# A change to a kernel

A Trainium2 kernel in raw Bass for eight cores. Each change is traced through the code before it is run; then its result is given, and at the end why.

## The inputs

From the reference program:

~~~python
kernel_name = 'mk_sandwich_d1_jaxref_2048_765626'
def setup_inputs(seed: int = 0):
    np.random.seed(seed)
    _w = jnp.asarray
    def _L0_attn_setup():
        import jax, jax.numpy as jnp
        import numpy as np
        D_MODEL = 2048
        N_HEADS = 16
        HEAD_DIM = D_MODEL // N_HEADS
        B, T = (2, 2048)
        key = jax.random.key(seed)
        ks = jax.random.split(key, 9)
        s = 0.02
        x = jax.random.normal(ks[0], (B, T, D_MODEL), dtype=jnp.float32)
        Wq = jax.random.normal(ks[1], (N_HEADS, D_MODEL, HEAD_DIM), dtype=jnp.float32) * s
        bq = jax.random.normal(ks[2], (N_HEADS, HEAD_DIM), dtype=jnp.float32) * s
        Wk = jax.random.normal(ks[3], (N_HEADS, D_MODEL, HEAD_DIM), dtype=jnp.float32) * s
        bk = jax.random.normal(ks[4], (N_HEADS, HEAD_DIM), dtype=jnp.float32) * s
        Wv = jax.random.normal(ks[5], (N_HEADS, D_MODEL, HEAD_DIM), dtype=jnp.float32) * s
        bv = jax.random.normal(ks[6], (N_HEADS, HEAD_DIM), dtype=jnp.float32) * s
        Wo = jax.random.normal(ks[7], (D_MODEL, D_MODEL), dtype=jnp.float32) * s
        bo = jax.random.normal(ks[8], (D_MODEL,), dtype=jnp.float32) * s
        return {'x': x, 'Wq': Wq, 'bq': bq, 'Wk': Wk, 'bk': bk, 'Wv': Wv, 'bv': bv, 'Wo': Wo, 'bo': bo}
    _L0_attn_in = _L0_attn_setup()
    def _L0_ffn_setup():
        import jax, jax.numpy as jnp
        import numpy as np
        EPS = 1e-07
        def per_token_quant_int8(x, eps=EPS):
            absmax = jnp.max(jnp.abs(x), axis=-1, keepdims=True)
            scale = jnp.maximum(absmax, eps) / 127.0
            q = jnp.clip(jnp.round(x / scale), -128, 127).astype(jnp.int8)
            return (q, scale)
        key = jax.random.key(seed)
        k1, k2, k3, k4 = jax.random.split(key, 4)
        B, S, IN, OUT = (4, 4096, 2048, 2048)
        x = jax.random.normal(k1, (B, S, IN), dtype=jnp.float32)
        weight = jax.random.randint(k2, (OUT, IN), -127, 128, dtype=jnp.int32).astype(jnp.int8)
        w_scale = jax.random.uniform(k3, (OUT, 1), dtype=jnp.float32) * 0.01 + 0.0001
        bias = jax.random.normal(k4, (OUT,), dtype=jnp.float32)
        return {'x': x, 'weight': weight, 'w_scale': w_scale, 'bias': bias}
    _L0_ffn_in = _L0_ffn_setup()
    _d = {
        "L0_attn_x": _L0_attn_in["x"],
        "L0_attn_Wq": _L0_attn_in["Wq"],
        "L0_attn_bq": _L0_attn_in["bq"],
        "L0_attn_Wk": _L0_attn_in["Wk"],
        "L0_attn_bk": _L0_attn_in["bk"],
        "L0_attn_Wv": _L0_attn_in["Wv"],
        "L0_attn_bv": _L0_attn_in["bv"],
        "L0_attn_Wo": _L0_attn_in["Wo"],
        "L0_attn_bo": _L0_attn_in["bo"],
        "L0_ffn_weight": _L0_ffn_in["weight"],
        "L0_ffn_w_scale": _L0_ffn_in["w_scale"],
        "L0_ffn_bias": _L0_ffn_in["bias"],
    }
    _x0 = _d["L0_attn_x"]
    _d["L0_attn_x"] = jax.random.normal(jax.random.fold_in(jax.random.key(seed), 1), (4, 4096, 2048), dtype=_x0.dtype)
    del _x0
    return _d
~~~

## The kernel

This version passes the check below. Parts that the changes do not touch are left out, as marked.

~~~python
import contextlib
import numpy as np
import ml_dtypes
import concourse.bass as bass
import concourse.mybir as mybir
from concourse.bass_utils import run_bass_kernel_spmd
F32 = mybir.dt.float32
BF16 = mybir.dt.bfloat16
I8 = mybir.dt.int8
ALU = mybir.AluOpType
AF = mybir.ActivationFunctionType
AX = mybir.AxisListType
LN_EPS = 1e-5
Q_EPS = 1e-7
ROUND = 12582912.0
T, C, H, D = 4096, 2048, 16, 128
NT = T // 128
KC = C // 128
NG = 4
SCALE = float(D) ** -0.5
LAG = 3
RP = 16
SB = 8
V2_AT = 10
class Plan:
    def __init__(self, tiles, chunks, queries, jobs, rounds):
        self.tiles, self.chunks, self.queries, self.jobs = tiles, chunks, queries, jobs
        self.rounds = rounds
        self.NK, self.NC = len(tiles), len(queries)
        self.q0 = queries[0][0]
        self.NQ = sum(n for _, n in queries)
        self.NJ = len(jobs)
        self.job_of = {job: j for j, job in enumerate(jobs)}
        self.last_k = max(j for j, (kind, _) in enumerate(jobs) if kind == "k")
        self.keys = []
# ... lines 36 to 38 left out
        self.steps = [(c, v) + k for c, ks in enumerate(self.keys) for v, k in enumerate(ks)]
        self.N = len(self.steps)
        self.first = [0]
        for ks in self.keys:
            self.first.append(self.first[-1] + len(ks))
        self.groups = [1 if len(ks) < 8 else 4 for ks in self.keys]
        self.masks = [0]
        for k in self.steps:
            self.masks.append(self.masks[-1] + k[4])
        self.ends = [v % SB == SB - 1 or v == len(self.keys[c]) - 1
                     for c, v, *_ in self.steps]
        self.batch = [sum(self.ends[:i]) for i in range(self.N)]
        self.NB = sum(self.ends)
        self.bounds = {}
        for j, (kind, c) in enumerate(jobs):
            if kind == "q":
                self.bounds[j] = ("q", c)
        for r, ks in enumerate(rounds):
            self.bounds[max(self.job_of[("k", c)] for c in ks)] = ("k", r)
        self.round_at = {c: (r, i) for r, ks in enumerate(rounds) for i, c in enumerate(ks)}
        self.done = [min(i for i in range(self.N) if self.filler(i + 1) >= 16 * j + 16)
                     for j in range(self.NJ)]
        self.comb_at = [self.first[c + 1] - 1 + LAG + 4 for c in range(self.NC)]
        taken = {x % self.N for x in self.comb_at}
        self.bound_at = {}
        for j in sorted(self.bounds):
            at = self.done[j] + 3
            while at % self.N in taken:
                at += 1
            taken.add(at % self.N)
            self.bound_at[at] = j
        order = []
        for t in range(self.NK):
# ... lines 72 to 90 left out
        self.misc = {use: n for n, use in enumerate(uses)}
        self.bound_order = [self.bounds[j][1] for j in sorted(self.bounds)
                            if self.bounds[j][0] == "q"]
    def filler(self, i):
        return min(16 * self.NJ, (16 * self.NJ * i + self.N - 3) // (self.N - 2))
    def bound_due(self, g):
        for h in (g // self.N + 1, g // self.N):
            i = g - (h - 1) * self.N
            if 1 <= h < H and i in self.bound_at:
                return h, self.bound_at[i]
        return None
    def comb_due(self, g):
        for h in (g // self.N, g // self.N - 1):
            i = g - h * self.N
            if 0 <= h < H and i in self.comb_at:
                return h, self.comb_at.index(i)
        return None
    def bounded_before(self, h, j):
        kind = self.jobs[j][0]
        before = [(g, i) for g in (h - 1, h) for i in self.bounds
                  if g >= 0 and self.bounds[i][0] == kind and (g, i) < (h, j)]
        return max(before) if before else None
    def xt(self, t, kc):
        a, n = next((a, n) for a, n in self.chunks if a <= t < a + n)
        return a * 128 * KC + kc * n * 128 + (t - a) * 128
    def frees(self, lo, hi):
        of = [j for j, (kind, c) in enumerate(self.jobs)
              for a, n in [(self.queries if kind == "q" else self.chunks)[c]]
              for x, m in self.chunks if x <= a < x + m
              if x * 128 * KC < hi and (x + m) * 128 * KC > lo]
        return max(of) if of else None
PLANS = [
    Plan(list(range(21)),
         [(0, 4), (4, 4), (8, 4), (12, 3), (15, 3), (18, 3)],
         [(0, 4), (4, 4), (8, 4), (12, 3), (15, 3), (18, 3)],
         [("q", 0), ("k", 5), ("k", 4), ("k", 3), ("q", 5), ("q", 4), ("q", 3),
          ("k", 0), ("k", 1), ("k", 2), ("q", 1), ("q", 2)],
         [[5, 4, 3], [0, 1, 2]]),
    Plan(list(range(20, 32)) + list(range(20)),
         [(4 * c, 4) for c in range(8)],
         [(1, 3), (4, 4), (8, 4)],
         [("q", 0), ("k", 7), ("k", 6), ("k", 5), ("k", 4), ("k", 3),
          ("k", 0), ("k", 1), ("k", 2), ("q", 1), ("q", 2)],
         [[7, 6, 5, 4], [3, 0, 1, 2]]),
]
NKM = max(p.NK for p in PLANS)
NQM = max(p.NQ for p in PLANS)
NCM = max(p.NC for p in PLANS)
KQ = max(p.NK + p.NQ for p in PLANS) * 128
SEMS = (["const_in", "cst", "wqk0", "wqk1"]
        + ["wv%d%d" % (s, k) for s in range(2) for k in range(4)] + ["bv%d" % g for g in range(NG)]
        + ["x_in%d" % i for i in range(3)]
        + ["bn_a", "ve_a", "sd_a", "rs_a", "nm_a", "ln_a", "tp_mm", "tp_ev"]
        + ["job_mm", "job_ev"] + ["vs%d" % i for i in range(4)] + ["vl0", "vl1"]
        + ["sq_ok", "misc_mm", "misc_rd", "kr_ok", "km_ok", "bt_ok", "pw_ok", "negb_ok"]
        + ["s_mm", "exp_ok", "mask_ok", "pv_mm", "den_mm", "hi_ok", "lo_ok", "rec_ok", "y_ev"]
        + ["ys%d" % i for i in range(4)]
        + ["wo%d" % i for i in range(4)] + ["w8%d" % i for i in range(4)]
        + ["cc_in", "bo_in", "bo_a", "bo_ok", "yj0", "yj1", "xc0", "xc1", "xc2"]
# ... lines 150 to 152 left out
class Seen:
    def __init__(self, eng, sems):
        self.eng, self.sems, self.top = eng, sems, {}
    def wait_ge(self, name, value):
        if value > self.top.get(name, 0):
            self.top[name] = value
            self.eng.wait_ge(self.sems[name], value)
def build_nc():
# ... lines 161 to 163 left out
    def dram(name, shape, dtype, kind=None):
        return (nc.dram_tensor(name, shape, dtype, kind=kind) if kind else
                nc.dram_tensor(name, shape, dtype)).ap()
# ... lines 167 to 177 left out
    masks_in = dram("masks_in", [128, 2 * 128], BF16, "ExternalInput")
# ... lines 179 to 182 left out
    with contextlib.ExitStack() as top:
        S = {k: top.enter_context(nc.semaphore(k)) for k in SEMS}
        base = 8448
        area = base + 2 * KC * T
        KB = 1024
        def at(name, shape, dtype, off):
            return nc.alloc_sbuf_tensor_at(name, shape, dtype, offset=off)
# ... lines 190 to 192 left out
        ident = at("ident", [128, 128], BF16, small)
# ... lines 194 to 220 left out
        A = area + 3 * KB
# ... lines 222 to 230 left out
        yT = at("yT", [128, 4, 512], BF16, A + 27 * KB)
# ... lines 232 to 234 left out
        lo = at("lo", [128, 512], BF16, A + 49 * KB)
        P = at("P", [128, RP, 512], BF16, A + 50 * KB)
        rb = at("rb", [128, 512], F32, A + 66 * KB)
        x1 = [at("x1_0", [128, C], F32, A), at("x1_1", [128, C], F32, A + 8 * KB),
              at("x1_2", [128, C], F32, A + 16 * KB)]
        wrk = at("wrk", [128, C], F32, A + 24 * KB)
        yj = at("yj", [128, 2, H, 128], BF16, A + 32 * KB)
# ... lines 242 to 244 left out
        qx = at("qx", [128, 2, KC, 128], BF16, A + 56 * KB)
        wsc = at("wsc", [128, C], F32, A + 68 * KB)
        fb = at("fb", [128, C], F32, A + 76 * KB)
        bof = at("bof", [128, C], F32, A)
        bhi = at("bhi", [128, C], BF16, A + 44 * KB)
        with nc.psum_tensor("tp", [128, 4, 1024], BF16) as tp:
            pass
        ps = top.enter_context(nc.psum_tensor("ps", [128, 8, 512], F32))
        S_BANK, Y_BANK, DEN, MISC, JOB = 0, 2, 4, 5, 6
        def xt_cols(pl, t0, n, kc):
            o = pl.xt(t0, kc)
            return xT[:, o:o + n * 128]
        def xt_half(pl, t, u):
            n = (pl.xt(t, 1) - pl.xt(t, 0)) // 128
            o = pl.xt(t, 8 * u)
            first = next(a for a, m in pl.chunks if a <= t < a + m)
            o -= (t - first) * 128
            return xT[:, o:o + 8 * n * 128].rearrange("p (k n) -> p k n", n=n * 128)[
                :, :, (t - first) * 128:(t - first) * 128 + 128]
        def k_cols(pl, h, a, n):
            return kq[h % 2][:, a * 128:(a + n) * 128]
        def q_cols(pl, h, a, n):
            o = (pl.NK + a - pl.q0) * 128
            return kq[h % 2][:, o:o + n * 128]
        def wo_cols(n, kc):
            o = (7 - n) * KC * 512 + kc * 512
            return xT[:, o:o + 512]
        def w8_cols(n, kc):
            o = (3 - n) * KC * 512 + kc * 512
            return xT[:, o:o + 512]
        def tile_order(pl):
            order = [("o", 0)]
            for j in range(1, pl.NQ):
                order += [("o", j), ("f", j - 1)]
            return order + [("f", pl.NQ - 1)]
        def sync_program(sp, pl):
            w = Seen(sp, S)
            NK, NQ, N = pl.NK, pl.NQ, pl.N
            def load_x(t):
                if t >= 3:
                    w.wait_ge("ln_a", t - 2)
                sp.dma_start(out=xin[:, t % 3, :], in_=x_seq[t * 128:(t + 1) * 128, :]
                             ).then_inc(S["x_in%d" % (t % 3)], 16)
            def store_v(g, t):
                n = pl.v_no[(g, t)]
                w.wait_ge("job_ev", pl.job_no[("v", g, t)] + 1)
                sp.dma_start(out=v_g[g, t * 128:(t + 1) * 128, :], in_=vst[:, n % 4, :]
                             ).then_inc(S["vs%d" % (n % 4)], 16)
            def load_bv(g):
                sp.dma_start(out=bvb[:, g * 512:(g + 1) * 512], in_=bv_b[:, g * 512:(g + 1) * 512]
                             ).then_inc(S["bv%d" % g], 16)
            load_x(0)
            sp.dma_start(out=ident[:, :], in_=masks_in[:, 0:128]).then_inc(S["const_in"], 16)
            load_x(1)
            load_bv(0)
            load_x(2)
            sp.dma_start(out=tri[:, :], in_=masks_in[:, 128:256]).then_inc(S["const_in"], 16)
            sp.dma_start(out=bqk[:, :], in_=bqk_cols).then_inc(S["const_in"], 16)
            load_x(3)
            for t in range(NK):
# ... lines 305 to 319 left out
            for h in range(H):
                if h >= 1 and h + 1 < H:
                    load_v(sp, w, pl, h + 1)
                if h == H - 1:
                    w.wait_ge("job_mm", pl.kq_end[H - 1])
                    sp.dma_start(out=wsc[:, :], in_=wsc_b).then_inc(S["cc_in"], 16)
                    sp.dma_start(out=fb[:, :], in_=fbias_b).then_inc(S["cc_in"], 16)
                    w.wait_ge("pv_mm", (H - 1) * N)
                    sp.dma_start(out=bof[0:1, :], in_=bo_row).then_inc(S["bo_in"], 16)
                    sp.dma_start(out=bof[32:33, :], in_=bo_row).then_inc(S["bo_in"], 16)
                for c, (a, m) in enumerate(pl.queries):
                    n = h * pl.NC + c
                    w.wait_ge("y_ev", n + 1)
                    sp.dma_start(
                        out=yt_h[a - pl.q0:a - pl.q0 + m, :, h, :].rearrange("t d q -> d t q"),
                        in_=yT[:, n % 4, 0:m * 128].rearrange("d (t q) -> d t q", q=128)
                        ).then_inc(S["ys%d" % (n % 4)], 16)
            def load_y(j):
                if j >= 2:
                    w.wait_ge("o_mm", 4 * (j - 1))
                for i in range(4):
                    w.wait_ge("ys%d" % i, 16 * len(range(i, H * pl.NC, 4)))
                sp.dma_start(out=yj[:, j % 2, :, :], in_=yt_h[j, :, :, :]
                             ).then_inc(S["yj%d" % (j % 2)], 16)
            def load_xc(j):
                if j >= 3:
                    w.wait_ge("out%d" % (j % 3), 16 * (j // 3))
                if j == 0:
                    w.wait_ge("bo_ok", 1)
                t = pl.q0 + j
                sp.dma_start(out=x1[j % 3][:, :], in_=x_seq[t * 128:(t + 1) * 128, :]
                             ).then_inc(S["xc%d" % (j % 3)], 16)
            load_y(0)
            load_y(1)
            w.wait_ge("y_ev", H * pl.NC)
            load_xc(0)
            load_xc(1)
# ... lines 357 to 370 left out
            for i in range(3):
                w.wait_ge("out%d" % i, 16 * len(range(i, NQ, 3)))
        def load_v(sp, w, pl, h):
            g, p = h // 4, h % 2
            last = max(pl.v_no[(g, t)] for t in range(pl.NK))
            for i in range(4):
                w.wait_ge("vs%d" % i, 16 * len(range(i, last + 1, 4)))
            if h < 2:
                w.wait_ge("job_mm", pl.v_end[2])
            else:
                w.wait_ge("pv_mm", (h - 1) * pl.N)
            sp.dma_start(out=v_sb[p][:, 0:pl.NK, :],
                         in_=v_g[g, 0:pl.NK * 128, (h % 4) * 128:(h % 4) * 128 + 128]
                         .rearrange("(t p) d -> p t d", p=128)).then_inc(S["vl%d" % p], 16)
        def store_out(sp, w, j):
            w.wait_ge("res_ok", j + 1)
            sp.dma_start(out=out_t[j * 128:(j + 1) * 128, :], in_=x1[j % 3][:, :]
                         ).then_inc(S["out%d" % (j % 3)], 16)
        def gpsimd_program(g, pl):
            w = Seen(g, S)
            NC, N = pl.NC, pl.N
            def load_wv(grp, k):
                s = grp % 2
                g.dma_start(out=wv[s][:, 4 * k:4 * k + 4, :],
                            in_=wv_p[grp, :, k * 2048:(k + 1) * 2048]
                            ).then_inc(S["wv%d%d" % (s, k)], 16)
            def load_wqk(h):
                p = 0 if h == 0 else (h - 1) % 2
                if h == 1:
                    w.wait_ge("job_mm", pl.kq_end[0])
                if h == 2:
                    w.wait_ge("job_ev", pl.v_end[3])
                    for i in range(4):
                        w.wait_ge("vs%d" % i, 16 * len(range(i, NG * pl.NK, 4)))
                if h >= 3:
                    w.wait_ge("job_mm", pl.kq_end[h - 2])
                g.dma_start(out=wqk[p][:, 0, :, :], in_=wq_p[h, :, :]).then_inc(S["wqk%d" % p], 16)
                g.dma_start(out=wqk[p][:, 1, :, :], in_=wk_p[h, :, :]).then_inc(S["wqk%d" % p], 16)
# ... lines 409 to 467 left out
        def tensor_program(pe, pl):
            w = Seen(pe, S)
            NK, NQ, NJ, NC, N = pl.NK, pl.NQ, pl.NJ, pl.NC, pl.N
            def transposes(t):
                w.wait_ge("ln_a", t + 1)
                for u in (2 * t, 2 * t + 1):
                    if u >= 4:
                        w.wait_ge("tp_ev", u - 3)
                    for k in range(8):
                        kc = (u % 2) * 8 + k
                        mm = pe.transpose(tp[:, u % 4, k * 128:(k + 1) * 128],
                                          xln[:, t % 2, kc * 128:(kc + 1) * 128], ident[:, :])
                    mm.then_inc(S["tp_mm"], 1)
            def open_job(job):
                if job >= 2:
                    w.wait_ge("job_ev", job - 1)
                return JOB + job % 2
            def v_job(grp, t):
                b = open_job(pl.job_no[("v", grp, t)])
                w.wait_ge("tp_ev", 2 * t + 2)
                for kc in range(KC):
                    w.wait_ge("wv%d%d" % (grp % 2, kc // 4), 16 * (grp // 2 + 1))
                    mm = pe.matmul(ps[:, b, :], xt_cols(pl, t, 1, kc), wv[grp % 2][:, kc, :],
                                   start=(kc == 0), stop=(kc == KC - 1))
                mm.then_inc(S["job_mm"], 1)
            def kq_matmul(h, m):
                j, kc = m // 16, m % 16
                kind, c = pl.jobs[j]
                a, n = (pl.queries if kind == "q" else pl.chunks)[c]
                p = 0 if h == 0 else (h - 1) % 2
                job = pl.job_no[("kq", h, j)]
                if kc == 0:
                    open_job(job)
                    w.wait_ge("wqk%d" % p, 32 * ((h + 1) // 2 + 1 if p == 0 else h // 2))
                mm = pe.matmul(ps[:, JOB + job % 2, 0:n * 128],
                               wqk[p][:, 0 if kind == "q" else 1, kc, :],
                               xt_cols(pl, a, n, kc), start=(kc == 0), stop=(kc == 15))
                if kc == 15:
                    mm.then_inc(S["job_mm"], 1)
            def open_misc(*use):
                if pl.misc[use] >= 1:
                    w.wait_ge("misc_rd", pl.misc[use])
            def bound_sums(h, j):
                kind, i = pl.bounds[j]
                w.wait_ge("sq_ok", h * NJ + j + 1)
                open_misc("bound", h, j)
                if kind == "q":
# ... lines 515 to 524 left out
            def scores(s):
                h, i = s // N, s % N
                c, v, kt, q0, _ = pl.steps[i]
                a, n = pl.queries[c]
                if v == 0:
                    j = max(pl.job_of[("q", c)], pl.last_k)
                    w.wait_ge("job_ev", pl.job_no[("kq", h, j)] + 1)
                if s >= 2:
                    w.wait_ge("exp_ok", s - 1)
                pe.matmul(ps[:, S_BANK + s % 2, q0 * 128:n * 128], k_cols(pl, h, kt, 1),
                          q_cols(pl, h, a + q0, n - q0), start=True, stop=True
                          ).then_inc(S["s_mm"], 1)
            def values(s):
                h, i = s // N, s % N
# ... lines 539 to 541 left out
                if masked:
                    w.wait_ge("mask_ok", h * pl.masks[N] + pl.masks[i + 1])
                else:
                    w.wait_ge("exp_ok", s + 1)
                if v == 0:
                    w.wait_ge("vl%d" % (h % 2), 16 * (h // 2 + 1))
                    if n >= 2:
                        w.wait_ge("y_ev", n - 1)
                pe.matmul(ps[:, Y_BANK + n % 2, q0 * 128:m], v_sb[h % 2][:, kt, :],
                          P[:, s % RP, q0 * 128:m], start=(v == 0),
                          stop=(v == len(pl.keys[c]) - 1)).then_inc(S["pv_mm"], 1)
            def sums(s):
                h, i = s // N, s % N
                c, v = pl.steps[i][:2]
                m = 128 * pl.queries[c][1]
                n, gr = h * NC + c, pl.groups[c]
                if v < SB and n >= 1:
                    w.wait_ge("lo_ok", n)
                for u in range(v - v % SB, v + 1):
                    q0, q = pl.keys[c][u][1], u % gr
                    mm = pe.matmul(ps[32 * q:32 * q + 32, DEN, q0 * 128:m], ones[:, 0:32],
                                   P[:, (s - v + u) % RP, q0 * 128:m],
                                   start=(u < gr), stop=(u >= len(pl.keys[c]) - gr))
                mm.then_inc(S["den_mm"], 1)
            def combine(h, c):
                sel = sel1 if pl.groups[c] == 1 else sel4
                m = 128 * pl.queries[c][1]
                w.wait_ge("lo_ok", h * NC + c + 1)
                open_misc("comb", h, c)
                pe.matmul(ps[:, MISC, 0:m], sel[:, :], hi[:, 0:m], start=True, stop=False)
                pe.matmul(ps[:, MISC, 0:m], sel[:, :], lo[:, 0:m], start=False, stop=True
                          ).then_inc(S["misc_mm"], 1)
            w.wait_ge("const_in", 48)
            transposes(0)
            for t in range(NK):
                if t + 1 < NK:
# ... lines 578 to 581 left out
            for t in range(V2_AT):
                v_job(1, t)
            w.wait_ge("cst", 1)
            for j in range(NJ):
                for kc in range(KC):
# ... lines 587 to 594 left out
            for s in range(H * N + LAG + 5):
                h, i = s // N, s % N
                if s < H * N:
                    scores(s)
                    if h + 1 < H:
                        for m in range(pl.filler(i), pl.filler(i + 1)):
                            kq_matmul(h + 1, m)
                if pl.comb_due(s):
                    combine(*pl.comb_due(s))
# ... lines 604 to 606 left out
                if 0 <= u < H * N:
                    values(u)
                    if pl.ends[u % N]:
                        sums(u)
            w.wait_ge("bo_ok", 1)
            for kind, j in tile_order(pl):
                if kind == "o":
# ... lines 614 to 619 left out
                    if j == 0:
                        w.wait_ge("y_ev", H * NC)
                    for n in range(4):
                        w.wait_ge("wo%d" % n, 64)
# ... lines 624 to 641 left out
        def scalar_program(a, pl):
            w = Seen(a, S)
            NK, NQ, NC, N = pl.NK, pl.NQ, pl.NC, pl.N
# ... lines 645 to 658 left out
                    a.activation(xt_half(pl, t, u % 2),
                                 tp[:, u % 4, :].rearrange("p (k n) -> p k n", n=128), AF.Copy
                                 ).then_inc(S["tp_ev"], 1)
            for s in range(H * N):
                h, i = s // N, s % N
                c, v, _, q0, _ = pl.steps[i]
                m = 128 * pl.queries[c][1]
                if v == 0:
                    w.wait_ge("negb_ok", h * NC + pl.bound_order.index(c) + 1)
                w.wait_ge("s_mm", s + 1)
                if s < RP:
                    for r in range(4):
                        w.wait_ge("vs%d" % r, 16 * len(range(r, NG * NK, 4)))
                else:
                    r = s - RP
                    w.wait_ge("pv_mm", r + 1)
                    w.wait_ge("den_mm", (r // N) * pl.NB + pl.batch[r % N] + 1)
                k = (h % 2) * NC + c
                a.activation(P[:, s % RP, q0 * 128:m], ps[:, S_BANK + s % 2, q0 * 128:m],
                             AF.Exp, bias=negb[:, k:k + 1], scale=SCALE).then_inc(S["exp_ok"], 1)
            def deviation(i):
                w.wait_ge("ve_c", i + 1)
                if i >= 1:
                    w.wait_ge("rs_c", i)
                a.activation(c_sd[:, :], c_ve[:, :], AF.Sqrt).then_inc(S["sd_c"], 1)
            def quantize(j):
                w.wait_ge("rc_ok", j + 1)
                a.activation(wrk[:, :], wrk[:, :], AF.Identity, bias=rnd[:, :],
                             scale=d_rc[:, j % 2:j % 2 + 1]).then_inc(S["qt_ok"], 1)
            def last_norm(j, i):
                deviation(i)
                w.wait_ge("nm_c", i + 1)
                w.wait_ge("fb_ok", j + 1)
                a.activation(fo[:, :], fo[:, :], AF.Identity, bias=c_nm[:, i % 4:i % 4 + 1],
                             scale=c_rs[:, i % 4:i % 4 + 1]).then_inc(S["ln4"], 1)
# ... lines 694 to 718 left out
        def vector_program(v, pl):
            w = Seen(v, S)
            NK, NQ, NJ, NC, N = pl.NK, pl.NQ, pl.NJ, pl.NC, pl.N
# ... lines 722 to 757 left out
            def x_stats(t):
                w.wait_ge("x_in%d" % (t % 3), 16 * (t // 3 + 1))
                if t >= 1:
                    w.wait_ge("nm_a", t)
                if t >= 4:
                    w.wait_ge("ln_a", t - 3)
                norm_of(xin[:, t % 3, :], t, "a")
            def v_out(grp, t):
                n, job = pl.v_no[(grp, t)], pl.job_no[("v", grp, t)]
                w.wait_ge("job_mm", job + 1)
                w.wait_ge("bv%d" % grp, 16)
                if n >= 4:
                    w.wait_ge("vs%d" % (n % 4), 16 * (n // 4))
                v.tensor_tensor(vst[:, n % 4, :], ps[:, JOB + job % 2, :],
                                bvb[:, grp * 512:(grp + 1) * 512], ALU.add
                                ).then_inc(S["job_ev"], 1)
# ... lines 774 to 790 left out
            def bound_max(h, j):
                kind, i = pl.bounds[j]
                use = pl.misc[("bound", h, j)]
                w.wait_ge("misc_mm", use + 1)
                if kind == "q":
                    m = 128 * pl.queries[i][1]
                    n = h * NC + pl.bound_order.index(i)
                    if n >= NC:
                        w.wait_ge("bt_ok", n - NC + 1)
                    v.tensor_reduce(qm[:, i:i + 1], ps[:, MISC, 0:m], AX.X, ALU.max
                                    ).then_inc(S["misc_rd"], 1)
                    return
                m = 128 * pl.chunks[pl.rounds[i][0]][1]
                v.tensor_reduce(kr[:, i:i + 1], ps[:, MISC, 0:m], AX.X, ALU.max
                                ).then_inc(S["misc_rd"], 1)
                if i == 0:
                    return
                w.wait_ge("misc_rd", use + 1)
                v.tensor_tensor(km1[:, :], kr[:, 0:1], kr[:, 1:2], ALU.max).then_inc(S["kr_ok"], 1)
                w.wait_ge("kr_ok", 3 * h + 1)
                for q in range(4):
                    last = v.tensor_copy(kq4[0:32, q:q + 1], km1[32 * q:32 * q + 32, :])
                last.then_inc(S["kr_ok"], 1)
                w.wait_ge("kr_ok", 3 * h + 2)
                v.tensor_reduce(kq4[32:64, 0:1], kq4[0:32, :], AX.X, ALU.max
                                ).then_inc(S["kr_ok"], 1)
                w.wait_ge("kr_ok", 3 * h + 3)
                if h >= 2:
                    w.wait_ge("bt_ok", (h - 1) * NC)
                for q in range(4):
                    v.tensor_copy(km[32 * q:32 * q + 32, h % 2:h % 2 + 1], kq4[32:64, 0:1]
                                  ).then_inc(S["km_ok"], 1)
            def mask(s):
                h, i = s // N, s % N
                _, _, _, q0, masked = pl.steps[i]
                if not masked:
                    return
                w.wait_ge("exp_ok", s + 1)
                blk = P[:, s % RP, q0 * 128:q0 * 128 + 128]
                v.tensor_tensor(blk, blk, tri[:, :], ALU.mult).then_inc(S["mask_ok"], 1)
            def split_sums(h, c):
                n, r, m = h * NC + c, 32 * pl.groups[c], 128 * pl.queries[c][1]
                w.wait_ge("den_mm", h * pl.NB + pl.batch[pl.first[c + 1] - 1] + 1)
                if n >= 1:
                    w.wait_ge("misc_mm", pl.misc[("comb", (n - 1) // NC, (n - 1) % NC)] + 1)
                v.tensor_copy(hi[0:r, 0:m], ps[0:r, DEN, 0:m]).then_inc(S["hi_ok"], 1)
                w.wait_ge("hi_ok", n + 1)
                v.tensor_tensor(lo[0:r, 0:m], ps[0:r, DEN, 0:m], hi[0:r, 0:m], ALU.subtract
                                ).then_inc(S["lo_ok"], 1)
            def invert(h, c, part):
                n, m = h * NC + c, 128 * pl.queries[c][1]
                use = pl.misc[("comb", h, c)]
                if part == 0:
                    w.wait_ge("misc_mm", use + 1)
                    if n >= 1:
                        w.wait_ge("y_ev", n)
                    v.reciprocal(rb[:, 0:m // 2], ps[:, MISC, 0:m // 2]).then_inc(S["rec_ok"], 1)
                    return
                v.reciprocal(rb[:, m // 2:m], ps[:, MISC, m // 2:m]).then_inc(S["misc_rd"], 1)
                w.wait_ge("rec_ok", n + 1)
                w.wait_ge("misc_rd", use + 1)
                w.wait_ge("pv_mm", h * N + pl.first[c + 1])
                if n >= 4:
                    w.wait_ge("ys%d" % (n % 4), 16 * (n // 4))
                v.tensor_tensor(yT[:, n % 4, 0:m], ps[:, Y_BANK + n % 2, 0:m], rb[:, 0:m], ALU.mult
                                ).then_inc(S["y_ev"], 1)
            def split_bias():
                w.wait_ge("bo_in", 32)
                w.wait_ge("sq_ok", H * NJ)
                w.wait_ge("s_mm", (H - 1) * N)
                w.wait_ge("misc_mm", max(n for use, n in pl.misc.items()
                                         if use[:2] == ("bound", H - 1)) + 1)
                v.memset(bohl[:, :], 0.0).then_inc(S["bo_a"], 1)
                v.tensor_copy(bhi[32:33, :], bof[32:33, :]).then_inc(S["bo_a"], 1)
                w.wait_ge("bo_a", 4)
                v.tensor_copy(bohl[0:1, :], bof[0:1, :])
                v.tensor_tensor(bohl[32:33, :], bof[32:33, :], bhi[32:33, :], ALU.subtract
                                ).then_inc(S["bo_ok"], 1)
            for t in range(3):
                x_stats(t)
# ... lines 871 to 873 left out
                    x_stats(t + 3)
                if t >= V2_AT:
                    v_out(1, t)
            w.wait_ge("const_in", 48)
            w.wait_ge("ln_a", NK)
            w.wait_ge("tp_mm", 2 * NK)
            v.memset(hi[:, :], 0.0)
            v.memset(lo[:, :], 0.0)
# ... lines 882 to 892 left out
            for i in range(4):
                w.wait_ge("vs%d" % i, 16 * len(range(i, NG * NK, 4)))
            for s in range(H * N + LAG + 8):
                if 1 <= s <= H * N:
# ... lines 897 to 905 left out
                    invert(*pl.comb_due(s - 2), 1)
                if s >= 1 and pl.bound_due(s - 1):
                    bound_max(*pl.bound_due(s - 1))
                if pl.comb_due(s + 3):
                    split_sums(*pl.comb_due(s + 3))
                if s == (H - 1) * N + 40:
                    split_bias()
            def quant_scale(j):
                w.wait_ge("ln3", j + 1)
                v.tensor_reduce(d_am[:, :], wrk[:, :], AX.X, ALU.max, apply_absolute_value=True
                                ).then_inc(S["am_ok"], 1)
                w.wait_ge("am_ok", j + 1)
                v.tensor_scalar(insc[:, j:j + 1], d_am[:, :], Q_EPS, r127[:, :], ALU.max,
                                ALU.mult).then_inc(S["sc_ok"], 1)
                w.wait_ge("sc_ok", j + 1)
                v.reciprocal(d_rc[:, j % 2:j % 2 + 1], insc[:, j:j + 1]).then_inc(S["rc_ok"], 1)
            def quant_out(j):
                w.wait_ge("qt_ok", j + 1)
                if j >= 1:
                    w.wait_ge("qx%d" % ((j - 1) % 2), 16 * ((j - 1) // 2 + 1))
                v.tensor_scalar(qn[:, :], wrk[:, :], ROUND, None, ALU.subtract
                                ).then_inc(S["qn_ok"], 1)
            def f_out(j, n):
                w.wait_ge("f_mm", 4 * j + n + 1)
                if j >= 1 and n == 0:
                    w.wait_ge("res_ok", j)
                v.scalar_tensor_tensor(fo[:, n * 512:(n + 1) * 512], ps[:, 4 + n, :],
                                       insc[:, j:j + 1], wsc[:, n * 512:(n + 1) * 512],
                                       ALU.mult, ALU.mult).then_inc(S["f_ev"], 1)
            def finish(j, i):
                w.wait_ge("fb_ok", j + 1)
                w.wait_ge("nm_c", i)
                norm_of(fo[:, :], i, "c")
                w.wait_ge("ln4", j + 1)
                v.tensor_tensor(x1[j % 3][:, :], fo[:, :], x1[j % 3][:, :], ALU.add
                                ).then_inc(S["res_ok"], 1)
            w.wait_ge("y_ev", H * NC)
            w.wait_ge("cc_in", 32)
            w.wait_ge("exp_ok", H * N)
            w.wait_ge("pv_mm", H * N)
            w.wait_ge("den_mm", H * pl.NB)
            i = 0
            for j in range(NQ + 1):
# ... lines 949 to 980 left out
        def sync(sp):
            even = sp.value_load(place) == 0
            with sp.If(even):
                sync_program(sp, PLANS[0])
            with sp.Else():
                sync_program(sp, PLANS[1])
        def gpsimd(g):
            even = g.value_load(place) == 0
            with g.If(even):
                gpsimd_program(g, PLANS[0])
            with g.Else():
                gpsimd_program(g, PLANS[1])
        def tensor(pe):
            even = pe.value_load(place) == 0
            with pe.If(even):
                tensor_program(pe, PLANS[0])
            with pe.Else():
                tensor_program(pe, PLANS[1])
        def scalar(a):
            even = a.value_load(place) == 0
            with a.If(even):
                scalar_program(a, PLANS[0])
            with a.Else():
                scalar_program(a, PLANS[1])
        def vector(v):
            even = v.value_load(place) == 0
            with v.If(even):
                vector_program(v, PLANS[0])
            with v.Else():
                vector_program(v, PLANS[1])
# ... lines 1011 to 1017 left out
def make_in_maps(x, Wq, bq, Wk, bk, Wv, bv, Wo, bo, w8, w_scale, fbias):
    bf = ml_dtypes.bfloat16
    B = x.shape[0]
    def per_head(w):
        return np.ascontiguousarray(
            w.reshape(H, KC, 128, D).transpose(0, 2, 1, 3).reshape(H, 128, C))
    def per_group(w):
        return np.ascontiguousarray(
            w.reshape(KC, 128, 4, 512).transpose(2, 1, 0, 3).reshape(4, 128, KC * 512))
# ... lines 1027 to 1038 left out
    for core in range(2 * B):
# ... lines 1040 to 1050 left out
def assemble_out(results, B):
    out = np.empty((B, T, C), np.float32)
    for core in range(2 * B):
        b, h = divmod(core, 2)
        pl = PLANS[h]
        o = np.asarray(results[core]["out"])
        for j in range(pl.NQ):
            t = pl.tiles[pl.q0 + j]
            out[b, t * 128:(t + 1) * 128, :] = o[j * 128:(j + 1) * 128, :]
    return out
_NC_CACHE = {}
def kernel(L0_attn_x, L0_attn_Wq, L0_attn_bq, L0_attn_Wk, L0_attn_bk,
# ... lines 1063 to 1065 left out
    B = x.shape[0]
# ... lines 1067 to 1079 left out
~~~

## The check

Each version is built for the chip and then run in the instruction-level simulator with its race detector on. The run must end, and the outputs must be finite and agree with the reference within bounds. A version can fail by a data race, a semaphore race, a deadlock, NaN or inf, wrong values, a read of memory that it has not written, or a refusal by the build. The simulator fills memory that was never written with NaN and refuses most reads of bytes that still belong to an earlier tile.

## Change 1, to the kernel above

~~~diff
--- before.py
+++ after.py
@@ -20,12 +20,12 @@
 SCALE = float(D) ** -0.5
 LAG = 3
 RP = 16
-SB = 8
+SB = 10
 V2_AT = 10
 class Plan:
-    def __init__(self, tiles, chunks, queries, jobs, rounds):
+    def __init__(self, tiles, chunks, queries, jobs, rounds, copies):
         self.tiles, self.chunks, self.queries, self.jobs = tiles, chunks, queries, jobs
-        self.rounds = rounds
+        self.rounds, self.copies = rounds, copies
         self.NK, self.NC = len(tiles), len(queries)
         self.q0 = queries[0][0]
         self.NQ = sum(n for _, n in queries)
@@ -41,13 +41,17 @@
         self.first = [0]
         for ks in self.keys:
             self.first.append(self.first[-1] + len(ks))
-        self.groups = [1 if len(ks) < 8 else 4 for ks in self.keys]
+        self.groups = [1 if ks[1][1] else 4 for ks in self.keys]
         self.masks = [0]
         for k in self.steps:
             self.masks.append(self.masks[-1] + k[4])
-        self.ends = [v % SB == SB - 1 or v == len(self.keys[c]) - 1
-                     for c, v, *_ in self.steps]
-        self.batch = [sum(self.ends[:i]) for i in range(self.N)]
+        self.batch, self.begin, self.ends = [], [], []
+        for ks in self.keys:
+            size = -(-len(ks) // -(-len(ks) // SB))
+            for v in range(len(ks)):
+                self.batch.append(sum(self.ends))
+                self.begin.append(v - v % size)
+                self.ends.append(v % size == size - 1 or v == len(ks) - 1)
         self.NB = sum(self.ends)
         self.bounds = {}
         for j, (kind, c) in enumerate(jobs):
@@ -56,16 +60,31 @@
         for r, ks in enumerate(rounds):
             self.bounds[max(self.job_of[("k", c)] for c in ks)] = ("k", r)
         self.round_at = {c: (r, i) for r, ks in enumerate(rounds) for i, c in enumerate(ks)}
-        self.done = [min(i for i in range(self.N) if self.filler(i + 1) >= 16 * j + 16)
+        cost = [1 + 2 * (queries if kind == "q" else chunks)[c][1]
+                for kind, c in jobs for _ in range(KC)]
+        room = [8 + queries[c][1] - q0 for c, _, _, q0, _ in self.steps[:-2]]
+        self.filler = [0]
+        for i in range(1, self.N + 1):
+            due, m = sum(cost) * sum(room[:i]), self.filler[-1]
+            while m < len(cost) and sum(cost[:m + 1]) * sum(room) <= due:
+                m += 1
+            self.filler.append(m)
+        self.done = [min(i for i in range(self.N) if self.filler[i + 1] >= 16 * j + 16)
                      for j in range(self.NJ)]
-        self.comb_at = [self.first[c + 1] - 1 + LAG + 4 for c in range(self.NC)]
-        taken = {x % self.N for x in self.comb_at}
+        self.split_at, self.comb_at = [], []
+        last = LAG + 6
+        for c in range(self.NC):
+            end = self.first[c + 1] - 1
+            self.split_at.append(max(end + LAG + 1, last + 1))
+            self.comb_at.append(max(self.split_at[-1] + 3, last + 5))
+            last = self.comb_at[-1]
+        taken = {(x + d) % self.N for x in self.comb_at for d in (-2, -1, 0, 1, 2, 3)}
         self.bound_at = {}
         for j in sorted(self.bounds):
             at = self.done[j] + 3
             while at % self.N in taken:
                 at += 1
-            taken.add(at % self.N)
+            taken |= {at % self.N, (at + 1) % self.N}
             self.bound_at[at] = j
         order = []
         for t in range(self.NK):
@@ -91,8 +110,6 @@
         self.misc = {use: n for n, use in enumerate(uses)}
         self.bound_order = [self.bounds[j][1] for j in sorted(self.bounds)
                             if self.bounds[j][0] == "q"]
-    def filler(self, i):
-        return min(16 * self.NJ, (16 * self.NJ * i + self.N - 3) // (self.N - 2))
     def bound_due(self, g):
         for h in (g // self.N + 1, g // self.N):
             i = g - (h - 1) * self.N
@@ -104,6 +121,18 @@
             i = g - h * self.N
             if 0 <= h < H and i in self.comb_at:
                 return h, self.comb_at.index(i)
+        return None
+    def split_due(self, g):
+        for h in (g // self.N, g // self.N - 1):
+            i = g - h * self.N
+            if 0 <= h < H and i in self.split_at:
+                return h, self.split_at.index(i)
+        return None
+    def copy_due(self, g):
+        for h in (g // self.N, g // self.N - 1):
+            i = g - h * self.N - LAG
+            if self.copies and 0 <= h < H and i in self.first[1:]:
+                return h, self.first.index(i) - 1
         return None
     def bounded_before(self, h, j):
         kind = self.jobs[j][0]
@@ -119,31 +148,30 @@
               for x, m in self.chunks if x <= a < x + m
               if x * 128 * KC < hi and (x + m) * 128 * KC > lo]
         return max(of) if of else None
+EVEN = [(0, 3), (3, 3), (6, 3), (9, 4), (13, 4), (17, 4)]
 PLANS = [
-    Plan(list(range(21)),
-         [(0, 4), (4, 4), (8, 4), (12, 3), (15, 3), (18, 3)],
-         [(0, 4), (4, 4), (8, 4), (12, 3), (15, 3), (18, 3)],
+    Plan(list(range(21)), EVEN, EVEN,
          [("q", 0), ("k", 5), ("k", 4), ("k", 3), ("q", 5), ("q", 4), ("q", 3),
           ("k", 0), ("k", 1), ("k", 2), ("q", 1), ("q", 2)],
-         [[5, 4, 3], [0, 1, 2]]),
+         [[5, 4, 3], [0, 1, 2]], True),
     Plan(list(range(20, 32)) + list(range(20)),
          [(4 * c, 4) for c in range(8)],
          [(1, 3), (4, 4), (8, 4)],
          [("q", 0), ("k", 7), ("k", 6), ("k", 5), ("k", 4), ("k", 3),
           ("k", 0), ("k", 1), ("k", 2), ("q", 1), ("q", 2)],
-         [[7, 6, 5, 4], [3, 0, 1, 2]]),
+         [[7, 6, 5, 4], [3, 0, 1, 2]], False),
 ]
 NKM = max(p.NK for p in PLANS)
 NQM = max(p.NQ for p in PLANS)
 NCM = max(p.NC for p in PLANS)
 KQ = max(p.NK + p.NQ for p in PLANS) * 128
-SEMS = (["const_in", "cst", "wqk0", "wqk1"]
+SEMS = (["id_in", "const_in", "cst", "wqk0", "wqk1"]
         + ["wv%d%d" % (s, k) for s in range(2) for k in range(4)] + ["bv%d" % g for g in range(NG)]
         + ["x_in%d" % i for i in range(3)]
         + ["bn_a", "ve_a", "sd_a", "rs_a", "nm_a", "ln_a", "tp_mm", "tp_ev"]
         + ["job_mm", "job_ev"] + ["vs%d" % i for i in range(4)] + ["vl0", "vl1"]
         + ["sq_ok", "misc_mm", "misc_rd", "kr_ok", "km_ok", "bt_ok", "pw_ok", "negb_ok"]
-        + ["s_mm", "exp_ok", "mask_ok", "pv_mm", "den_mm", "hi_ok", "lo_ok", "rec_ok", "y_ev"]
+        + ["s_mm", "exp_ok", "mask_ok", "pv_mm", "den_mm", "hi_ok", "lo_ok", "rec_ok", "yc_ok", "y_ev"]
         + ["ys%d" % i for i in range(4)]
         + ["wo%d" % i for i in range(4)] + ["w8%d" % i for i in range(4)]
         + ["cc_in", "bo_in", "bo_a", "bo_ok", "yj0", "yj1", "xc0", "xc1", "xc2"]
@@ -235,6 +263,8 @@
         lo = at("lo", [128, 512], BF16, A + 49 * KB)
         P = at("P", [128, RP, 512], BF16, A + 50 * KB)
         rb = at("rb", [128, 512], F32, A + 66 * KB)
+        even = PLANS[0].NK * 256
+        ysb = [at("ysb%d" % p, [128, 512], F32, A + 8 * KB * p + even) for p in range(2)]
         x1 = [at("x1_0", [128, C], F32, A), at("x1_1", [128, C], F32, A + 8 * KB),
               at("x1_2", [128, C], F32, A + 16 * KB)]
         wrk = at("wrk", [128, C], F32, A + 24 * KB)
@@ -245,7 +275,7 @@
         qx = at("qx", [128, 2, KC, 128], BF16, A + 56 * KB)
         wsc = at("wsc", [128, C], F32, A + 68 * KB)
         fb = at("fb", [128, C], F32, A + 76 * KB)
-        bof = at("bof", [128, C], F32, A)
+        bof = at("bof", [128, C], F32, A + 32 * KB)
         bhi = at("bhi", [128, C], BF16, A + 44 * KB)
         with nc.psum_tensor("tp", [128, 4, 1024], BF16) as tp:
             pass
@@ -294,7 +324,7 @@
                 sp.dma_start(out=bvb[:, g * 512:(g + 1) * 512], in_=bv_b[:, g * 512:(g + 1) * 512]
                              ).then_inc(S["bv%d" % g], 16)
             load_x(0)
-            sp.dma_start(out=ident[:, :], in_=masks_in[:, 0:128]).then_inc(S["const_in"], 16)
+            sp.dma_start(out=ident[:, :], in_=masks_in[:, 0:128]).then_inc(S["id_in"], 16)
             load_x(1)
             load_bv(0)
             load_x(2)
@@ -324,7 +354,7 @@
                     w.wait_ge("job_mm", pl.kq_end[H - 1])
                     sp.dma_start(out=wsc[:, :], in_=wsc_b).then_inc(S["cc_in"], 16)
                     sp.dma_start(out=fb[:, :], in_=fbias_b).then_inc(S["cc_in"], 16)
-                    w.wait_ge("pv_mm", (H - 1) * N)
+                    w.wait_ge("s_mm", (H - 1) * N)
                     sp.dma_start(out=bof[0:1, :], in_=bo_row).then_inc(S["bo_in"], 16)
                     sp.dma_start(out=bof[32:33, :], in_=bo_row).then_inc(S["bo_in"], 16)
                 for c, (a, m) in enumerate(pl.queries):
@@ -344,11 +374,10 @@
             def load_xc(j):
                 if j >= 3:
                     w.wait_ge("out%d" % (j % 3), 16 * (j // 3))
-                if j == 0:
-                    w.wait_ge("bo_ok", 1)
                 t = pl.q0 + j
                 sp.dma_start(out=x1[j % 3][:, :], in_=x_seq[t * 128:(t + 1) * 128, :]
                              ).then_inc(S["xc%d" % (j % 3)], 16)
+            w.wait_ge("bo_ok", 1)
             load_y(0)
             load_y(1)
             w.wait_ge("y_ev", H * pl.NC)
@@ -546,7 +575,7 @@
                 if v == 0:
                     w.wait_ge("vl%d" % (h % 2), 16 * (h // 2 + 1))
                     if n >= 2:
-                        w.wait_ge("y_ev", n - 1)
+                        w.wait_ge("yc_ok" if pl.copies else "y_ev", n - 1)
                 pe.matmul(ps[:, Y_BANK + n % 2, q0 * 128:m], v_sb[h % 2][:, kt, :],
                           P[:, s % RP, q0 * 128:m], start=(v == 0),
                           stop=(v == len(pl.keys[c]) - 1)).then_inc(S["pv_mm"], 1)
@@ -555,9 +584,9 @@
                 c, v = pl.steps[i][:2]
                 m = 128 * pl.queries[c][1]
                 n, gr = h * NC + c, pl.groups[c]
-                if v < SB and n >= 1:
+                if pl.begin[i] == 0 and n >= 1:
                     w.wait_ge("lo_ok", n)
-                for u in range(v - v % SB, v + 1):
+                for u in range(pl.begin[i], v + 1):
                     q0, q = pl.keys[c][u][1], u % gr
                     mm = pe.matmul(ps[32 * q:32 * q + 32, DEN, q0 * 128:m], ones[:, 0:32],
                                    P[:, (s - v + u) % RP, q0 * 128:m],
@@ -571,7 +600,7 @@
                 pe.matmul(ps[:, MISC, 0:m], sel[:, :], hi[:, 0:m], start=True, stop=False)
                 pe.matmul(ps[:, MISC, 0:m], sel[:, :], lo[:, 0:m], start=False, stop=True
                           ).then_inc(S["misc_mm"], 1)
-            w.wait_ge("const_in", 48)
+            w.wait_ge("id_in", 16)
             transposes(0)
             for t in range(NK):
                 if t + 1 < NK:
@@ -597,7 +626,7 @@
                 if s < H * N:
                     scores(s)
                     if h + 1 < H:
-                        for m in range(pl.filler(i), pl.filler(i + 1)):
+                        for m in range(pl.filler[i], pl.filler[i + 1]):
                             kq_matmul(h + 1, m)
                 if pl.comb_due(s):
                     combine(*pl.comb_due(s))
@@ -659,6 +688,13 @@
                     a.activation(xt_half(pl, t, u % 2),
                                  tp[:, u % 4, :].rearrange("p (k n) -> p k n", n=128), AF.Copy
                                  ).then_inc(S["tp_ev"], 1)
+            def copy_values(h, c):
+                n, m = h * NC + c, 128 * pl.queries[c][1]
+                w.wait_ge("pv_mm", h * N + pl.first[c + 1])
+                if n >= 2:
+                    w.wait_ge("y_ev", n - 1)
+                a.activation(ysb[n % 2][:, 0:m], ps[:, Y_BANK + n % 2, 0:m], AF.Copy
+                             ).then_inc(S["yc_ok"], 1)
             for s in range(H * N):
                 h, i = s // N, s % N
                 c, v, _, q0, _ = pl.steps[i]
@@ -676,6 +712,11 @@
                 k = (h % 2) * NC + c
                 a.activation(P[:, s % RP, q0 * 128:m], ps[:, S_BANK + s % 2, q0 * 128:m],
                              AF.Exp, bias=negb[:, k:k + 1], scale=SCALE).then_inc(S["exp_ok"], 1)
+                if pl.copy_due(s):
+                    copy_values(*pl.copy_due(s))
+            for s in range(H * N, H * N + LAG + 1):
+                if pl.copy_due(s):
+                    copy_values(*pl.copy_due(s))
             def deviation(i):
                 w.wait_ge("ve_c", i + 1)
                 if i >= 1:
@@ -849,9 +890,14 @@
                 v.reciprocal(rb[:, m // 2:m], ps[:, MISC, m // 2:m]).then_inc(S["misc_rd"], 1)
                 w.wait_ge("rec_ok", n + 1)
                 w.wait_ge("misc_rd", use + 1)
-                w.wait_ge("pv_mm", h * N + pl.first[c + 1])
                 if n >= 4:
                     w.wait_ge("ys%d" % (n % 4), 16 * (n // 4))
+                if pl.copies:
+                    w.wait_ge("yc_ok", n + 1)
+                    v.tensor_tensor(yT[:, n % 4, 0:m], ysb[n % 2][:, 0:m], rb[:, 0:m], ALU.mult
+                                    ).then_inc(S["y_ev"], 1)
+                    return
+                w.wait_ge("pv_mm", h * N + pl.first[c + 1])
                 v.tensor_tensor(yT[:, n % 4, 0:m], ps[:, Y_BANK + n % 2, 0:m], rb[:, 0:m], ALU.mult
                                 ).then_inc(S["y_ev"], 1)
             def split_bias():
@@ -874,7 +920,7 @@
                     x_stats(t + 3)
                 if t >= V2_AT:
                     v_out(1, t)
-            w.wait_ge("const_in", 48)
+            w.wait_ge("const_in", 32)
             w.wait_ge("ln_a", NK)
             w.wait_ge("tp_mm", 2 * NK)
             v.memset(hi[:, :], 0.0)
@@ -906,8 +952,8 @@
                     invert(*pl.comb_due(s - 2), 1)
                 if s >= 1 and pl.bound_due(s - 1):
                     bound_max(*pl.bound_due(s - 1))
-                if pl.comb_due(s + 3):
-                    split_sums(*pl.comb_due(s + 3))
+                if pl.split_due(s):
+                    split_sums(*pl.split_due(s))
                 if s == (H - 1) * N + 40:
                     split_bias()
             def quant_scale(j):
~~~

### Trace

1. The diff in order.
 - `SB` 8→10; `Plan` gains `copies`.
 - `groups` is chosen by `ks[1][1]`; `batch`, `begin` and `ends` use equal batches.
 - `filler` becomes a list; `split_at` and `comb_at` are spaced; `taken` is widened.
 - `split_due` and `copy_due` are added.
 - The even plan has chunks 3,3,3,4,4,4.
 - Semaphores `id_in` and `yc_ok` are added.
 - `ysb` lies at A+8K*p+5376; `bof` moves to A+32K.
 - `ident` signals `id_in`; the `bof` load waits on `s_mm`; `bo_ok` moves ahead of `load_y`.
 - `values`, `sums`, `invert` and the split dispatch are edited; ScalarE gains `copy_values`; VectorE waits `const_in` 32.

2. Batches. Even key counts are 3,6,9,13,17,21 (with `first` = 0,3,9,18,31,48,69, N=69), if the left-out lines build causal keys. Sizes are 3,6,9,7,9,7. Odd counts 24,28,32 give 8,10,8. Can the 16-slot `P` ring lock up? `exp(s)` waits for the batch holding s-16, which ends at s-7 at the latest, and TensorE issues that at step s-4. `scores(s-4)` needs only exp s-6. No cycle exists. `sums` reads slots `(s - v + u) % RP`, at most 10 of 16, and `den_mm` at `batch+1` guards their reuse. `batch` is taken before `ends` is appended, so its numbering matches `NB`.

3. Groups. Chunk (3,3) now takes four quadrants with six keys. Each quadrant's `start=(u < gr)` matmul must cover all columns, so keys 0..3 need q0=0. In ascending order key 3 is the first diagonal tile with q0=0; keys 4 and 5 have q0 1 and 2. That is just enough. Chunk (0,3) has `ks[1][1]`=1 and takes one group. `stop` falls at u>=2, the last use of each quadrant. The key order sits in left-out lines; it must already put q0=0 first for the odd plan's group of four.

4. Split and combine times. Starting from last=9, even splits are 10,15,21,34,51,72 and combines 14,19,24,37,54,75. `sums` of chunk 1 comes at TensorE step 8+3=11 and waits `lo_ok` for chunk 0, set at VectorE iteration 10. That split needs `den_mm` from step 5. Chunk 1's split at 15 waits for the combine at 14. The last chunk's split falls at 3 of the next head, and that head's first `sums` is at step 5. Each is satisfied by earlier work. At the tail, the combine is H*N+6 in a loop reaching H*N+7, and `invert` part 1 is H*N+8 in a loop reaching H*N+10. Odd splits 27,55,87 and combines 30,58,90 fit the same bounds.

5. Filler. `room` has N-2 entries, so `filler[N-2]` equals 16*NJ and `self.filler[i + 1]` stays within N+1 entries. Even cost totals 1536, about 23 per step, so job 11 ends near 66. Its bound lands at 69, which is 0 modulo N and outside {4..9}. Job 10 ends near 61 with its bound near 64, job 9 near 56 with 59. Is `negb_ok` late? Chunk 1's first exp is step 3 and chunk 2's is step 9; both bounds come earlier. Bounds keep job order: roughly 10,28,33,41,45,59,64,69. `bound_sums` and the VectorE dispatch are partly left out; so is the construction of `uses`, whose order cannot be checked.

6. Layout from chunks. Key round [5,4,3] has widths 4,4,4 and [0,1,2] has 3,3,3, so `m` from `rounds[i][0]` fits each. `xt_half` and `frees` derive from `chunks`, so they follow the new split.

7. `copy_values`, first trips. `copy_due` fires at `first[c+1]+3`: 6,12,21,34,51,72. At 6 the copy waits `pv_mm` 3; `values(2)` was issued at TensorE step 5. `values` for chunk 2 opens bank 2 at step 12 and waits `yc_ok` 1, given at ScalarE step 6. Copy n=2 at 21 waits `y_ev` 1, from VectorE iteration 16. Middle trip, next head: chunk 1's values at relative step 6 wait for the previous chunk 5 copy at relative step 3, and copy 1 at 12 waits for that chunk's `y_ev` at 8. Last: g=H*N+3 is inside `range(H * N, H * N + LAG + 1)`. One copy fires per chunk, in order, so the `yc_ok` counts are exact.

8. Does anyone read `ysb` or the Y bank unordered? `invert` waits `yc_ok` n+1, the write; the rewrite waits `y_ev` n-1, the read two chunks back. TensorE's bank rewrite waits `yc_ok`. VectorE no longer reads Y in the even plan, and the odd plan keeps `pv_mm` and `y_ev`. The output projection waits `y_ev` H*NC, which follows every copy. The operands are fp32, from PSUM by ScalarE and from SBUF by VectorE, both legal.

9. Bytes of `ysb`: 5376+2048=7424, under 8192. `load_v` writes `0:pl.NK`, which is 21*256=5376 bytes, so they touch but do not overlap, provided `v_sb[p]` starts at A+8K*p (its line is left out). Earlier users of the area are ordered by ScalarE's wait for all `vs` at s<RP. `x1` is loaded after `y_ev` H*NC.

10. `bof` at A+32K..40K. What was there? `kq` lines are left out. A `kq` half is 43*256=11008 bytes, and the gap after `yT` ends at 31K fits one. The new wait `s_mm >= (H-1)*N` ends head 14's reads of `kq[0]`, the half that head 15 does not use. That it is this half cannot be confirmed from printed lines. `yj` covers exactly 32K..40K, so `load_y(0)` would overwrite `bof`; `w.wait_ge("bo_ok", 1)` now stands before it. `bo_ok` comes from the last VectorE reader, issued after the other readers on that strict FIFO. `split_bias` at iteration (H-1)*N+40 needs `bo_in`, which needs head 14's last `y_ev`, given at relative 8. That closes.

11. Constants. `const_in` now receives `tri` and `bqk`, 32 in all, and VectorE waits the full 32. TensorE waits `id_in` 16 before it reads `ident`. Is `bqk` ordered for projection evacuation? VectorE, which evacuates the projections, itself waits `const_in` 32 ahead of head 0's; TensorE waits `cst` before head 0's projections, and its increment is left out. A left-out `const_in` 48 wait would hang, yet none is printed.

12. Weighing. No printed line gives a fault. The riskiest new access is `ysb` in the tail of the value buffer, closed by the 5376-byte load extent and by `yc_ok`/`y_ev`. Next is `bof` over the idle key/query half, resting on `s_mm` and an unprinted address. The forecast is a pass, with the remaining doubt in that placement and in the unseen schedule lines.

Verdict before the run: it passes the check (chance of passing: 84 in 100).

### Result

The version passed the check. It also gave the right result on a Trainium2 chip.

## Why change 1 passed

A near version failed with a data race:

~~~text
RaceCondition: Single-core race (core 0)
READ(ysb0_92) without proper synchronization with prior op WRITE(bof_105) that updates bo_in to 16, but this READ only waited on bo_in >= 0. The prior op is SDMA packets on HWDGE queue of SP (qSPDynamicHW) engines 0 (#220 on engine 0).
Prior Instruction I-561 :  SP DMACopy out=[dt.float32@bof_105_set:[[2048, 1], [1, 2048]]] in=[dt.float32@bo_row_set:[[2048, 1], [1, 2048]]] queue=qSPDynamicHW mode=Copy oob_is_err=True cce_op=AluOpType.bypass single_packet=False ant_dge_precooked=True  update:S[bo_in]+=16
[cut]
~~~

From that version to this one:

~~~diff
--- before.py
+++ after.py
@@ -276,5 +276,5 @@
         wsc = at("wsc", [128, C], F32, A + 68 * KB)
         fb = at("fb", [128, C], F32, A + 76 * KB)
-        bof = at("bof", [128, C], F32, A)
+        bof = at("bof", [128, C], F32, A + 32 * KB)
         bhi = at("bhi", [128, C], BF16, A + 44 * KB)
         with nc.psum_tensor("tp", [128, 4, 1024], BF16) as tp:
@@ -355,5 +355,5 @@
                     sp.dma_start(out=wsc[:, :], in_=wsc_b).then_inc(S["cc_in"], 16)
                     sp.dma_start(out=fb[:, :], in_=fbias_b).then_inc(S["cc_in"], 16)
-                    w.wait_ge("pv_mm", (H - 1) * N)
+                    w.wait_ge("s_mm", (H - 1) * N)
                     sp.dma_start(out=bof[0:1, :], in_=bo_row).then_inc(S["bo_in"], 16)
                     sp.dma_start(out=bof[32:33, :], in_=bo_row).then_inc(S["bo_in"], 16)
@@ -375,9 +375,8 @@
                 if j >= 3:
                     w.wait_ge("out%d" % (j % 3), 16 * (j // 3))
-                if j == 0:
-                    w.wait_ge("bo_ok", 1)
                 t = pl.q0 + j
                 sp.dma_start(out=x1[j % 3][:, :], in_=x_seq[t * 128:(t + 1) * 128, :]
                              ).then_inc(S["xc%d" % (j % 3)], 16)
+            w.wait_ge("bo_ok", 1)
             load_y(0)
             load_y(1)
~~~

The change adds `ysb`, two ScalarE-filled buffers that VectorE reads in every head of the even plan. `ysb0` is 2048 bytes from A+5376 to A+7424. The near version kept `bof = at("bof", [128, C], F32, A)`, 8192 bytes from A, so its row covers `ysb0` on partitions 0 and 32. Its guard, `w.wait_ge("pv_mm", (H - 1) * N)`, ends the `values` reads up to head 14, but `ysb0` stays in use through head 15.

The message says this: I-561 writes `bof_105`, and `READ(ysb0_92)` had waited only on `bo_in >= 0`. The reader is not printed; likely it is the multiply in `invert`, the only printed read of `ysb`. The rule, from the message, is that a read of bytes a DMA writes must be ordered against that DMA's completion.

`A + 32 * KB` removes the overlap: both `ysb` buffers end by A+15616. The new place has its own neighbours. `s_mm >= (H - 1) * N` ends all score reads up to head 14; head 14 reads `kq[0]`, and `bof` likely lies over that half, whose address is not printed. `yj` fills exactly A+32K to A+40K, so `w.wait_ge("bo_ok", 1)` now precedes `load_y(0)`. That wait states the order directly. `load_y(0)` also waits for every `ys`, and the last of those stores needs a `y_ev` that VectorE issues after `split_bias`, so the printed code does not show that leaving the wait in `load_xc` would race (not run).

The trace in hindsight. The forecast was right. Steps 8 to 10 decided it: `ysb` handshakes, its extent, and the order of `bof` and `yj`. No step compared `bof` with `ysb`, the near version's fault; the printed addresses settle it.

Step 5 is off: "roughly 10,28,33,41,45,59,64,69". With ascending causal keys `room` sums to 764, giving 10, 28, 34, 41, 46, 60, 65, 69. Jobs 9 and 10 finish at 57 and 62, against "near 56" and "near 61". None of these lands in `taken`, and the order stands.

The head-14 key/query placement in step 10, `v_sb`'s base in step 9 and the key order in steps 2 and 3 rested on left-out lines or guesses; the pass settles them for the checker.

To carry over. When a new buffer is carved from spare bytes inside a reused area, compare its byte range and lifetime with every tensor placed over that area, late ones such as a bias row included. When such a tensor is moved, re-derive both its entry wait and the wait of whatever overwrites it next.
